# A change to a kernel

A Trainium2 kernel in raw Bass. Each change is traced through the code before it is run; then its result is given, and at the end why.

## The inputs

The reference program's inputs, by name, type and shape:

~~~text
x: float32 [6250, 256]
src: int32 [100000]
dst: int32 [100000]
L0_gnn_W: float32 [8, 256, 32]
L0_gnn_a_src: float32 [8, 32, 1]
L0_gnn_a_dst: float32 [8, 32, 1]
L0_ffn_gate_w: float32 [256, 16]
L0_ffn_gate_b: float32 [16]
L0_ffn_w1: float32 [16, 256, 512]
L0_ffn_b1: float32 [16, 512]
L0_ffn_w2: float32 [16, 512, 256]
L0_ffn_b2: float32 [16, 256]
L0_ffn_gamma: float32 [256]
L0_ffn_beta: float32 [256]
~~~

## The kernel

This version passes the check below. Parts that the changes do not touch are left out, as marked.

~~~python
from contextlib import ExitStack
import concourse.bass as bass
from concourse import mybir
from concourse.alu_op_type import AluOpType as ALU
ACT = mybir.ActivationFunctionType
AXIS_FREE = mybir.AxisListType.X
F32 = mybir.dt.float32
I32 = mybir.dt.int32
U32 = mybir.dt.uint32
P = 128
NODES = 6250
EDGES = 100000
HEADS, F_IN, F_OUT = 8, 256, 32
EXPERTS, HIDDEN, TOP_K = 16, 512, 2
LN_EPS = 1e-5
SUM_EPS = 1e-10
SLOPE = 0.2
FAR_BELOW = -1e30
EXP_TOP = 80.0
TILES = -(-NODES // P)
LAST_ROWS = NODES - (TILES - 1) * P
CHUNKS = -(-EDGES // P)
GROUP = 8
GROUPS = -(-(CHUNKS + TILES - 1) // GROUP)
STEPS = GROUPS * GROUP
STEP_BLOCKS = -(-STEPS // P)
ROW = F_IN + HEADS
AD = HEADS + 1
BATCH = 7
BATCHES = TILES // BATCH
SLOT_TILES = (NODES * TOP_K + EXPERTS * (P - 1)) // P
BLOCKS = EXPERTS * TILES
NO_ROW = 1 << 20
KC = F_IN // P
FC = HIDDEN // P
assert TILES % BATCH == 0 and SLOT_TILES <= P and ROW <= 512
class Marks:
    def __init__(self):
        self.at = {}
    def put(self, name, sem, value):
        assert name not in self.at, name
        self.at[name] = (sem, value)
class Queue:
    def __init__(self, marks, sem):
        self.marks, self.sem, self.count, self.items = marks, sem, 0, []
    def do(self, emit, name=None):
        if name is not None:
            self.count += 1
            self.marks.put(name, self.sem, self.count)
        self.items.append(("do", emit, self.sem if name is not None else None))
    def dma(self, emit, counter, name):
        counter[1] += 16
        if name is not None:
            self.marks.put(name, counter[0], counter[1])
        self.items.append(("dma", emit, counter[0]))
    def wait(self, *names):
        for name in names:
            self.items.append(("wait", name, None))
    def emit(self, eng):
        passed = {}
        for kind, what, sem in self.items:
            if kind == "wait":
                s, value = self.marks.at[what]
                if passed.get(s.name, 0) < value:
                    eng.wait_ge(s, value)
                    passed[s.name] = value
            else:
                ins = what(eng)
                if sem is not None:
                    ins.then_inc(sem, 16 if kind == "dma" else 1)
def build_program(nc, x, src, dst, w_gnn, a_src, a_dst, gate_w, gate_b, w1, b1, w2, b2, gamma, beta, out):
    ctx = ExitStack()
    with ctx:
        ctx.enter_context(nc.allow_non_contiguous_dma(reason="one dst per chunk, few and small"))
        def sb(name, shape, dt=F32):
            return ctx.enter_context(nc.sbuf_tensor(name, shape, dt))
        def dram(name, shape, dt=F32):
            return nc.dram_tensor(name, shape, dt, kind="Internal").ap()
        def sem(name):
            return ctx.enter_context(nc.semaphore(name))
        def counter(name):
            return [sem(name), 0]
        node_rows = dram("node_rows", [TILES * P, ROW])
# ... lines 84 to 87 left out
        src_pad = dram("src_pad", [CHUNKS * P], I32)
        dst_pad = dram("dst_pad", [CHUNKS * P], I32)
# ... lines 90 to 95 left out
        w1_sb = region0[:, :]
        w2_sb = region1[:, :]
        acc = region1[:, 0:TILES * ROW]
        acc_t = acc.rearrange("p (t c) -> p t c", c=ROW)
        over_chunks = region1[:, 0:10 * CHUNKS].rearrange("p (n c) -> p n c", c=CHUNKS)
        first_bc, delta_bc, iota_chunk, junk = [over_chunks[:, n, :] for n in range(4)]
# ... lines 102 to 105 left out
        def next_behind(parts, width):
            nonlocal behind
            behind += width
            return region1[0:parts, behind - width:behind]
        rows_i = next_behind(P, 4 * P).rearrange("p (s m) -> p s m", m=P).bitcast(I32)
        rows_f = next_behind(P, 4 * P).rearrange("p (s m) -> p s m", m=P)
# ... lines 112 to 116 left out
        dloc = region3[:, 0:STEPS]
        src_idx = region3[:, STEPS:2 * STEPS].bitcast(U32)
# ... lines 119 to 122 left out
        cut = [0, TILES * EXPERTS, TILES * 8, TILES * 8, (TILES + 1) * EXPERTS]
# ... lines 124 to 131 left out
        ident = sb("ident", [P, P])
        before = sb("before", [P, P])
        ones = sb("ones", [P, P])
        kcol_i = sb("kcol_i", [P, STEP_BLOCKS], I32)
        kcol = sb("kcol", [P, STEP_BLOCKS])
        step_c = sb("step_c", [P, STEP_BLOCKS])
        step_ci = sb("step_ci", [P, STEP_BLOCKS], U32)
        step_d = sb("step_d", [P, STEP_BLOCKS])
        step_t = sb("step_t", [P, STEP_BLOCKS])
        step_t128 = sb("step_t128", [P, STEP_BLOCKS])
        step_tc = sb("step_tc", [P, STEP_BLOCKS])
        tile_row = sb("tile_row", [1, STEP_BLOCKS * P], I32)
        tfirst = sb("tfirst", [1, GROUPS])
# ... lines 145 to 194 left out
        bank = [ctx.enter_context(nc.psum_tensor(f"bank{i}", [P, 512], F32)) for i in range(8)]
        marks = Marks()
        V = Queue(marks, sem("vector_done"))
        S = Queue(marks, sem("scalar_done"))
        T = Queue(marks, sem("tensor_done"))
        G = Queue(marks, sem("pool_done"))
        D = Queue(marks, sem("sync_done"))
        def copy_s(out_, in_):
            return lambda e: e.activation(out_, in_, ACT.Copy)
        ld = {n: counter(f"ld_{n}") for n in ("dstcopy", "srccopy", "ends", "wg", "gate", "b1")}
# ... lines 205 to 262 left out
        V.do(lambda e: e.tensor_copy(iota_col[:, :], iota_col_i[:, :]))
        V.do(lambda e: e.tensor_copy(kcol[:, :], kcol_i[:, :]))
        V.do(lambda e: e.tensor_copy(iota_chunk, junk.bitcast(I32)), "iota_f")
        V.wait("iota_f")
        V.do(lambda e: e.tensor_scalar(ident[:, :], iota_row[:, :], iota_col[:, :], None, ALU.is_equal))
        V.do(lambda e: e.tensor_scalar(before[:, :], iota_row[:, :], iota_col[:, :], None, ALU.is_gt))
        V.do(lambda e: e.memset(ones[:, :], 1.0), "consts")
        V.do(lambda e: e.tensor_scalar(row_ok[:, :], iota_col[:, :], float(LAST_ROWS), None, ALU.is_lt))
        V.do(lambda e: e.memset(tile_base[:, :, HEADS:AD], 1.0))
        V.do(lambda e: e.memset(neg_max[:, 0:1], -FAR_BELOW))
# ... lines 273 to 280 left out
        V.do(lambda e: e.scalar_tensor_tensor(row_b[:, :], row_b[:, :], 1.0, row_a[:, :], ALU.add,
                                              ALU.subtract), "t2")
        V.wait("t2")
        V.do(lambda e: e.tensor_tensor_scan(row_c[:, :], row_d[:, :], row_b[:, :], 0.0, ALU.mult, ALU.add),
             "t3")
        V.wait("t3")
        V.do(lambda e: e.tensor_tensor(row_c[:, :], row_c[:, :], row_b[:, :], ALU.subtract), "t4")
        V.wait("t4")
        V.do(lambda e: e.tensor_tensor(row_d[:, :], row_a[:, :], row_c[:, :], ALU.subtract), "t5")
        T.wait("consts", "t5")
        for n, row in enumerate((row_c, row_d)):
            for b in range(2):
                lo, hi = b * 512, min(CHUNKS, b * 512 + 512)
                T.do(lambda e, n=n, b=b, row=row, lo=lo, hi=hi: e.matmul(
                    bank[2 * n + b][:, 0:hi - lo], ones[0:1, :], row[:, lo:hi], start=True, stop=True),
                    ("chunk_bc", n, b))
        for n, to in enumerate((first_bc, delta_bc)):
            for b in range(2):
                lo, hi = b * 512, min(CHUNKS, b * 512 + 512)
                S.wait(("chunk_bc", n, b))
                S.do(copy_s(to[:, lo:hi], bank[2 * n + b][:, 0:hi - lo]), ("chunk_sb", n, b))
        V.wait(("chunk_sb", 1, 1))
        for b in range(STEP_BLOCKS):
            V.do(lambda e, b=b: e.tensor_scalar(junk, first_bc, kcol[:, b:b + 1], 0.0, ALU.is_le, ALU.add,
                                                accum_out=step_c[:, b:b + 1]), ("count", b))
            V.wait(("count", b))
        V.do(lambda e: e.tensor_scalar(step_c[:, :], step_c[:, :], -1.0, None, ALU.add), "step_c")
        V.wait("step_c")
        V.do(lambda e: e.tensor_copy(step_ci[:, :], step_c[:, :]), "step_ci")
        for b in range(STEP_BLOCKS):
            V.do(lambda e, b=b: e.scalar_tensor_tensor(junk, iota_chunk, step_c[:, b:b + 1], delta_bc,
                                                       ALU.is_equal, ALU.mult,
                                                       accum_out=step_d[:, b:b + 1]), ("delta", b))
            V.wait(("delta", b))
        V.do(lambda e: e.tensor_tensor(step_t[:, :], step_d[:, :], kcol[:, :], ALU.add), "step_t")
        V.wait("step_t")
        V.do(lambda e: e.tensor_scalar(step_t128[:, :], step_t[:, :], float(P), None, ALU.mult))
        V.do(lambda e: e.tensor_scalar(step_tc[:, :], step_t[:, :], float(TILES - 1), None, ALU.min), "step_tc")
        T.wait("step_tc", ("chunk_sb", 1, 1))
        for n, col in enumerate((step_tc, step_t)):
            for b in range(STEP_BLOCKS):
                T.do(lambda e, n=n, b=b, col=col: e.transpose(
                    bank[2 * n + b // 4][0:1, (b % 4) * P:(b % 4 + 1) * P], col[:, b:b + 1], ident[:, :]),
                    ("tile_tr", n, b))
        V.wait(("tile_tr", 0, STEP_BLOCKS - 1))
        V.do(lambda e: e.tensor_copy(tile_row[:, 0:512], bank[0][0:1, :]))
        V.do(lambda e: e.tensor_copy(tile_row[:, 512:STEP_BLOCKS * P], bank[1][0:1, 0:STEP_BLOCKS * P - 512]),
             "tile_row")
        V.wait(("tile_tr", 1, STEP_BLOCKS - 1))
        half = 512 // GROUP
        V.do(lambda e: e.tensor_copy(tfirst[:, 0:half], bank[2][0:1, 0:512:GROUP]))
        V.do(lambda e: e.tensor_copy(tfirst[:, half:GROUPS], bank[3][0:1, 0:(GROUPS - half) * GROUP:GROUP]),
             "tfirst")
        rows_d = [counter(f"rows_dma{i}") for i in range(4)]
        for b in range(STEP_BLOCKS):
            if b == 0:
                G.wait("step_ci", "src_pad", "dst_pad")
            for n, table in enumerate((src_pad, dst_pad)):
                slot = 2 * (b % 2) + n
                if b >= 2:
                    G.wait(("rows_f", b - 2, n))
                G.dma(lambda e, b=b, slot=slot, table=table: e.indirect_dma_start(
                    rows_i[:, slot, :], None, table.rearrange("(c e) -> c e", e=P),
                    bass.IndirectOffsetOnAxis(step_ci[:, b:b + 1], 0)), rows_d[slot], ("rows", b, n))
        G.wait(("delta", STEP_BLOCKS - 1), "tfirst", ("chunk_bc", 1, 1), "table0")
        G.do(lambda e: e.memset(acc, 0.0), "acc0")
        for b in range(STEP_BLOCKS):
            for n in range(2):
                slot = 2 * (b % 2) + n
                V.wait(("rows", b, n))
                if b >= 2:
                    V.wait(("rows_tr", b - 2, n))
                if n == 0:
                    V.do(lambda e, slot=slot: e.tensor_copy(rows_f[:, slot, :], rows_i[:, slot, :]),
                         ("rows_f", b, n))
                else:
                    V.do(lambda e, slot=slot, b=b: e.tensor_scalar(
                        rows_f[:, slot, :], rows_i[:, slot, :], step_t128[:, b:b + 1], None, ALU.subtract),
                        ("rows_f", b, n))
                T.wait(("rows_f", b, n))
                if b >= 2:
                    T.wait(("rows_sb", b - 2, n))
                elif b == 0:
                    T.wait("tfirst")
                T.do(lambda e, slot=slot: e.transpose(bank[slot][:, 0:P], rows_f[:, slot, :], ident[:, :]),
                     ("rows_tr", b, n))
                w = min(P, STEPS - b * P)
                to = (src_idx, dloc)[n][:, b * P:b * P + w]
                S.wait(("rows_tr", b, n))
                S.do(copy_s(to, bank[slot][:, 0:w]), ("rows_sb", b, n))
        tmp_a = region2[:, 7 * 1024:7 * 1024 + F_IN]
        for c in range(KC):
            for n in range(2):
                V.wait("wg")
                V.do(lambda e, c=c, n=n: e.tensor_tensor(tmp_a, w_cat[:, c, 0:F_IN], a_bc[:, n, :], ALU.mult),
                     ("wa", c, n))
                V.wait(("wa", c, n))
# ... lines 378 to 383 left out
        s_buf = region2[:, 2048:3072].rearrange("p (s f) -> p s f", f=F_IN)
        h_buf = region2[:, 3072:3072 + 8 * ROW].rearrange("p (s c) -> p s c", c=ROW)
        h_out = [counter(f"h_out{i}") for i in range(2)]
        s_out = [counter(f"s_out{i}") for i in range(4)]
        def var_plus_eps(tag, t0, n):
            V.wait((tag, "aggr", t0 + n - 1))
            V.do(lambda e: e.tensor_scalar(var_eps[:, t0:t0 + n], mean_var[:, t0:t0 + n, 1], LN_EPS, None,
                                           ALU.add), (tag, "var_eps", t0))
        def root(tag, t0, n):
            S.wait((tag, "var_eps", t0))
            S.do(lambda e: e.activation(std[:, t0:t0 + n], var_eps[:, t0:t0 + n], ACT.Sqrt), (tag, "std", t0))
        def var_std(tag, t0, n):
            var_plus_eps(tag, t0, n)
            root(tag, t0, n)
        def inv_std(tag, t0, n, rstd=rstd):
            V.wait((tag, "std", t0))
            V.do(lambda e: e.reciprocal(rstd[:, t0:t0 + n], std[:, t0:t0 + n]), (tag, "rstd", t0))
        def rstd_of(tag, t0, n):
            var_std(tag, t0, n)
            inv_std(tag, t0, n)
        def stats_of(tag, t, tile_ap):
            k = t % BATCH
            V.do(lambda e: e.bn_stats(stats[:, k, :], tile_ap), (tag, "stats", t))
            V.wait((tag, "stats", t))
            V.do(lambda e: e.bn_aggr(mean_var[:, t, :], stats[:, k, :]), (tag, "aggr", t))
        def many_stats(tag, t0, tile_ap):
            for t in range(t0, t0 + BATCH + 1):
                if t < t0 + BATCH:
                    V.do(lambda e, t=t: e.bn_stats(stats[:, t % BATCH, :], tile_ap(t)), (tag, "stats", t))
                if t > t0:
                    V.wait((tag, "stats", t - 1))
                    V.do(lambda e, t=t: e.bn_aggr(mean_var[:, t - 1, :], stats[:, (t - 1) % BATCH, :]),
                         (tag, "aggr", t - 1))
        H_GROUP = 4
        def a_stats(q):
            V.wait(("x", q))
            many_stats("A", q * BATCH, lambda t: x_all[:, t, :])
            rstd_of("A", q * BATCH, BATCH)
        a_stats(0)
        T.wait(("w_cat", KC - 1, 1))
        for t in range(TILES):
            q, s4 = t // BATCH, t % 4
            if t % BATCH == 3 and q + 1 < BATCHES:
                a_stats(q + 1)
            if t >= 4:
                V.wait(("A_tr", t - 4), ("A_s", t - 4))
            V.wait(("A", "rstd", q * BATCH))
            V.do(lambda e, t=t, s4=s4: e.tensor_scalar(
                xn_buf[:, s4, :], x_all[:, t, :], mean_var[:, t, 0:1], rstd[:, t:t + 1], ALU.subtract,
                ALU.mult), ("A_xn", t))
            G.wait(("A_xn", t))
            if t >= 4:
                G.wait(("s_out", t - 4))
            G.do(lambda e, t=t, s4=s4: e.tensor_tensor(s_buf[:, s4, :], x_all[:, t, :], xn_buf[:, s4, :],
                                                       ALU.add), ("A_s", t))
            D.wait(("A_s", t))
            D.dma(lambda e, t=t, s4=s4: e.dma_start(x_plus_xn[t * P:(t + 1) * P, :], s_buf[:, s4, :]),
                  s_out[s4], ("s_out", t))
            T.wait(("A_xn", t))
            if t == 0:
                T.wait(("rows_sb", STEP_BLOCKS - 1, 1))
            if t >= 2:
                T.wait(("A_xt", t - 2))
            for c in range(KC):
                T.do(lambda e, t=t, c=c, s4=s4: e.transpose(
                    bank[t % 2][:, c * P:(c + 1) * P], xn_buf[:, s4, c * P:(c + 1) * P], ident[:, :]),
                    ("A_tr", t) if c == KC - 1 else None)
            S.wait(("A_tr", t))
            if t >= 4:
                S.wait(("A_mm", t - 4))
            S.do(copy_s(xt_buf[:, s4, :], bank[t % 2][:, 0:F_IN]), ("A_xt", t))
            def a_matmul(t):
                s4 = t % 4
                T.wait(("A_xt", t))
                if t >= 2:
                    T.wait(("A_h", t - 2), ("A_ad", t - 2))
                for c in range(KC):
                    T.do(lambda e, t=t, c=c, s4=s4: e.matmul(
                        bank[2 + t % 2][:, 0:ROW + HEADS], xt_buf[:, s4, c * P:(c + 1) * P], w_cat[:, c, :],
                        start=(c == 0), stop=(c == KC - 1)), ("A_mm", t) if c == KC - 1 else None)
                s8 = t % 8
                S.wait(("A_mm", t))
                if t >= 8 and t % H_GROUP == 0:
                    S.wait(("h_out", t // H_GROUP - 2))
                S.do(copy_s(h_buf[:, s8, :], bank[2 + t % 2][:, 0:ROW]), ("A_h", t))
                S.do(copy_s(tile_base[:, t, 0:HEADS], bank[2 + t % 2][:, ROW:ROW + HEADS]), ("A_ad", t))
                if t % H_GROUP == H_GROUP - 1 or t == TILES - 1:
                    g = t // H_GROUP
                    n = t % H_GROUP + 1
                    D.wait(("A_h", t))
                    D.dma(lambda e, g=g, n=n: e.dma_start(
                        node_rows[g * H_GROUP * P:(g * H_GROUP + n) * P, :].rearrange("(t p) c -> p t c", p=P),
                        h_buf[:, (g % 2) * H_GROUP:(g % 2) * H_GROUP + n, :]), h_out[g % 2], ("h_out", g))
            if t >= 1:
                a_matmul(t - 1)
        a_matmul(TILES - 1)
        H_OUTS = (TILES - 1) // H_GROUP + 1
        T.wait("b1", ("A_h", TILES - 1), ("A_ad", TILES - 1))
        for f in range(FC):
            T.do(lambda e, f=f: e.transpose(bank[7][:, f * EXPERTS:(f + 1) * EXPERTS],
                                            b1_rows[:, f * P:(f + 1) * P], ident[0:EXPERTS, 0:EXPERTS]),
                 ("b1_tr", f))
        S.wait(("b1_tr", FC - 1))
        S.do(copy_s(b1_col[:, :, :].rearrange("p c e -> p (c e)"), bank[7][:, 0:FC * EXPERTS]), "b1_col")
        w1_ld = counter("ld_w1")
        D.wait(("A_xn", TILES - 1), ("A_s", TILES - 1))
        for e0 in range(0, EXPERTS, 4):
            for c in range(KC):
                D.dma(lambda e, e0=e0, c=c: e.dma_start(
                    w1_sb.rearrange("p (x c f) -> p x c f", c=KC, f=HIDDEN)[:, e0:e0 + 4, c, :],
                    w1[e0:e0 + 4, c * P:(c + 1) * P, :].rearrange("x p f -> p x f")), w1_ld,
                    "w1" if e0 + 4 == EXPERTS and c == KC - 1 else None)
        slot_at = [region2[:, i * GROUP * ROW:(i + 1) * GROUP * ROW] for i in range(3)]
        fourth = TILES * ROW + 8 * P
        slot_at.append(region1[:, fourth:fourth + GROUP * ROW])
        gathered = [v.rearrange("p (j c) -> p j c", c=ROW) for v in slot_at]
        SLOTS = len(gathered)
        row_in = [counter(f"row_in{i}") for i in range(SLOTS)]
        for g in range(GROUPS):
            if g == 0:
                for i in (H_OUTS - 2, H_OUTS - 1):
                    G.wait(("h_out", i))
                G.wait(("rows_sb", STEP_BLOCKS - 1, 0))
                for t in range(TILES - 4, TILES):
                    G.wait(("s_out", t))
# ... lines 509 to 511 left out
            if g >= SLOTS:
                G.wait(("agg", g - SLOTS, GROUP - 1))
            for j in range(GROUP):
                k = g * GROUP + j
                G.dma(lambda e, g=g, j=j, k=k: e.indirect_dma_start(
                    gathered[g % SLOTS][:, j, :], None, node_rows,
                    bass.IndirectOffsetOnAxis(src_idx[:, k:k + 1], 0)), row_in[g % SLOTS],
                    ("row_in", g) if j == GROUP - 1 else None)
        TR_BANKS, Z_BANKS, M_BANK, AGG_BANKS = (0, 1), (2, 3), 4, (5, 6, 7)
        def b_onehot(g, js):
            if g >= GROUPS:
                return
            if g == 0:
                V.wait(("rows_sb", STEP_BLOCKS - 1, 1))
            if g >= 3:
                V.wait(("agg", g - 3, GROUP - 1))
            for j in js:
                k = g * GROUP + j
                V.do(lambda e, g=g, j=j, k=k: e.tensor_scalar(
                    onehot[:, (g % 3) * GROUP + j, :], iota_row[:, :], dloc[:, k:k + 1], None, ALU.is_equal),
                    ("onehot", g, j) if j % 4 == 3 else None)
        def b_transposes(g, halves=(0, 1)):
            for half in halves:
                T.wait(("onehot", g, half * 4 + 3))
                if g >= 1:
                    T.wait(("oh_t", g - 1, half))
                for j in range(half * 4, half * 4 + 4):
                    T.do(lambda e, g=g, j=j, half=half: e.transpose(
                        bank[TR_BANKS[half]][:, (j % 4) * P:(j % 4 + 1) * P],
                        onehot[:, (g % 3) * GROUP + j, :], ident[:, :]),
                        ("oh_tr", g, half) if j % 4 == 3 else None)
                S.wait(("oh_tr", g, half))
                if g >= 1:
                    S.wait(("ad_mm", g - 1))
                S.do(copy_s(onehot_t[:, half * 4:half * 4 + 4, :].rearrange("p s m -> p (s m)"),
                            bank[TR_BANKS[half]][:, :]), ("oh_t", g, half))
        def b_attn_dst(g):
            T.wait(("oh_t", g, 1))
            if g == 0:
                T.wait("tile_row", "inits", ("A_ad", TILES - 1))
            if g >= 2:
                T.wait(("z_add", g - 2), ("cap", g - 2))
            def emit(e, g=g):
                _, tiles = nc.values_load_multi_w_load_instructions(
                    tile_row[0:1, g * GROUP:(g + 1) * GROUP], engines=[mybir.EngineType.PE], min_val=0,
                    max_val=TILES - 1, skip_runtime_bounds_check_because="the value was clamped on chip")
                flat = tile_base[:, :, :].rearrange("p t c -> p (t c)")
                for j in range(GROUP):
                    ins = e.matmul(bank[Z_BANKS[g % 2]][:, j * AD:(j + 1) * AD], onehot_t[:, j, :],
                                   flat[:, bass.ds(tiles[j] * AD, AD)], start=True, stop=True)
                return ins
            T.do(emit, ("ad_mm", g))
            S.wait(("ad_mm", g))
            if g >= 2:
                S.wait(("z_cap", g - 2))
            S.do(lambda e, g=g: e.activation(
                cap[:, g % 2, :],
                bank[Z_BANKS[g % 2]][:, 0:GROUP * AD].rearrange("p (j c) -> p j c", c=AD)[:, :, HEADS],
                ACT.Copy, bias=FAR_BELOW, scale=-2.0 * FAR_BELOW), ("cap", g))
# ... lines 571 to 592 left out
        def b_max_tr(g):
            T.wait(("zmax", g))
            if g >= 1:
                T.wait(("gmax", g - 1))
            T.do(lambda e: e.transpose(bank[M_BANK][0:1, 0:P], zmax[:, g % 2:g % 2 + 1], ident[:, :]),
                 ("max_tr", g))
        def b_max(g):
            V.wait(("max_tr", g))
            V.do(lambda e: e.tensor_reduce(gmax[:, g % 2:g % 2 + 1], bank[M_BANK][0:1, 0:P], AXIS_FREE,
                                           ALU.max), ("gmax", g))
            V.wait(("gmax", g))
            V.do(lambda e: e.tensor_tensor(run_max[:, g + 1:g + 2], run_max[:, g:g + 1],
                                           gmax[:, g % 2:g % 2 + 1], ALU.max), ("run_max", g))
        def b_max_bc(g):
            T.wait(("run_max", g))
            if g >= 1:
                T.wait(("neg_max", g - 1))
            T.do(lambda e: e.matmul(bank[M_BANK][:, P + 8:P + 9], ones[0:1, :], run_max[:, g + 1:g + 2],
                                    start=True, stop=True), ("max_bc", g))
        def b_exp(g):
            S.wait(("max_bc", g))
            S.do(lambda e: e.activation(neg_max[:, g + 1:g + 2], bank[M_BANK][:, P + 8:P + 9], ACT.Copy,
                                        scale=-1.0), ("neg_max", g))
            S.wait(("neg_max", g), ("z_cap", g))
            S.do(lambda e: e.activation(gathered[g % SLOTS][:, :, F_IN:ROW], z[:, g % 2, :, :], ACT.Exp,
                                        bias=neg_max[:, g + 1:g + 2]), ("p", g))
            S.do(lambda e: e.activation(fall[:, g:g + 1], neg_max[:, g:g + 1], ACT.Exp, scale=-1.0,
                                        bias=neg_max[:, g + 1:g + 2]), ("fall", g))
        def b_weigh(g, quarter):
            V.wait(("p", g))
            js = slice(quarter * 2, quarter * 2 + 2)
            hv = gathered[g % SLOTS][:, js, 0:F_IN].rearrange("p j (h o) -> p j h o", o=F_OUT)
            pv = gathered[g % SLOTS][:, js, F_IN:ROW].unsqueeze(3).broadcast_to([P, 2, HEADS, F_OUT])
            V.do(lambda e: e.tensor_tensor(hv, hv, pv, ALU.mult), ("weigh", g, quarter))
        def b_aggregate(g, js):
            for j in js:
                k = g * GROUP + j
                T.wait(("weigh", g, j // 2))
                if k >= 3:
                    T.wait(("add", (k - 3) // GROUP, (k - 3) % GROUP))
                T.do(lambda e, g=g, j=j, k=k: e.matmul(
                    bank[AGG_BANKS[k % 3]][:, 0:ROW], onehot[:, (g % 3) * GROUP + j, :],
                    gathered[g % SLOTS][:, j, :], start=True, stop=True), ("agg", g, j))
        add_tiles = {}
        def b_add_tiles(g):
            def load(e):
                _, add_tiles[g] = nc.values_load_multi_w_load_instructions(
                    tile_row[0:1, g * GROUP:(g + 1) * GROUP], engines=[mybir.EngineType.DVE], min_val=0,
                    max_val=TILES - 1, skip_runtime_bounds_check_because="the value was clamped on chip")
            if g == 0:
                V.wait("acc0", "tile_row")
            V.do(load)
        def b_add(g, j):
            k = g * GROUP + j
            if j == 0:
                V.wait(("fall", g))
            V.wait(("agg", g, j))
            if k >= 1:
                V.wait(("add", (k - 1) // GROUP, (k - 1) % GROUP))
            def emit(e):
                rows = acc[:, bass.ds(add_tiles[g][j] * ROW, ROW)]
                new = bank[AGG_BANKS[k % 3]][:, 0:ROW]
                if j == 0:
                    return e.scalar_tensor_tensor(rows, rows, fall[:, g:g + 1], new, ALU.mult, ALU.add)
                return e.tensor_tensor(rows, rows, new, ALU.add)
            V.do(emit, ("add", g, j))
        b_onehot(0, range(GROUP))
        b_transposes(0)
        b_attn_dst(0)
        for g in range(GROUPS + 1):
            now, last, more = g < GROUPS, g >= 1, g + 1 < GROUPS
            if last:
                b_add_tiles(g - 1)
            if now:
                b_logits(g)
            for j in range(GROUP):
                if last:
                    b_add(g - 1, j)
                if j < 4:
                    b_onehot(g + 1, (4 + j,))
                if now and j == 1:
                    b_max(g)
                if now and j >= 4:
                    b_weigh(g, j - 4)
            if last:
# ... lines 678 to 689 left out
            if more:
                b_transposes(g + 1, (1,))
            if last:
                b_aggregate(g - 1, range(6, GROUP))
            if more:
                b_attn_dst(g + 1)
        LAST = ("add", GROUPS - 1, GROUP - 1)
        T.wait("tfirst", LAST)
        T.do(lambda e: e.matmul(bank[0][:, 0:GROUPS], ones[0:1, :], tfirst[:, :], start=True, stop=True),
             "tfirst_bc")
        V.wait("tfirst_bc", ("neg_max", GROUPS - 1))
        V.do(lambda e: e.tensor_scalar(late[:, :], bank[0][:, 0:GROUPS], iota_col[:, :], -FAR_BELOW,
                                       ALU.is_gt, ALU.mult), "late")
        V.wait("late")
        V.do(lambda e: e.tensor_tensor(late[:, :], late[:, :], neg_max[:, 1:GROUPS + 1], ALU.add), "late2")
        V.wait("late2")
        V.do(lambda e: e.tensor_reduce(late_min[:, :], late[:, :], AXIS_FREE, ALU.min), "late_min")
        V.wait("late_min")
        V.do(lambda e: e.tensor_scalar(late_min[:, :], late_min[:, :], neg_max[:, GROUPS:GROUPS + 1], EXP_TOP,
                                       ALU.subtract, ALU.min), "late3")
        S.wait("late3")
        S.do(lambda e: e.activation(late_min[:, :], late_min[:, :], ACT.Exp), "late4")
        T.wait("late4", "late")
        T.do(lambda e: e.transpose(bank[0][0:1, 0:P], late_min[:, :], ident[:, :]), "eps_tr")
        V.wait("eps_tr")
        V.do(lambda e: e.tensor_scalar(eps_row[:, :], bank[0][0:1, 0:P], SUM_EPS, None, ALU.mult), "eps_row")
        T.wait("eps_row")
        T.do(lambda e: e.matmul(bank[1][:, 0:TILES], ones[0:1, :], eps_row[:, 0:TILES], start=True, stop=True),
             "eps_bc")
        V.wait("eps_bc")
        V.do(lambda e: e.tensor_copy(eps_bc[:, :], bank[1][:, 0:TILES]), "eps")
        V.do(lambda e: e.tensor_scalar(base[:, 0, :], iota_row[:, 0:EXPERTS], float(TILES * P), None, ALU.mult),
             "base0")
        s_all = region2[:, 0:2 * BATCH * F_IN].rearrange("p (s t f) -> p s t f", s=2, f=F_IN)
        y_all = region2[:, 2 * BATCH * F_IN:4 * BATCH * F_IN].rearrange("p (s t f) -> p s t f", s=2, f=F_IN)
        yt_buf = region2[:, 4 * BATCH * F_IN:4 * BATCH * F_IN + 2 * F_IN].rearrange("p (s f) -> p s f", f=F_IN)
        s_in = [counter(f"s_in{i}") for i in range(2)]
        y_out = [counter(f"y_out{i}") for i in range(2)]
        x1_out = [counter(f"x1_out{i}") for i in range(2)]
        table_dma = counter("table_dma")
        w2_ld = counter("ld_w2")
        w2_at = 0
        def rows_of(table, q):
            return table[q * BATCH * P:(q + 1) * BATCH * P, :].rearrange("(t p) f -> p t f", p=P)
        def c_load(q):
            if q < 2:
                D.wait(("agg", GROUPS - 4 + q, GROUP - 1))
            else:
                D.wait(("x1_out", q - 2), ("C_y0", (q - 1) * BATCH - 1))
            D.dma(lambda e: e.dma_start(s_all[:, q % 2, :, :], rows_of(x_plus_xn, q)), s_in[q % 2], ("s_in", q))
# ... lines 740 to 763 left out
        def c_shift(q):
            t0 = q * BATCH
            inv_std("C", t0, BATCH)
            V.wait(("C", "rstd", t0))
            V.do(lambda e: e.scalar_tensor_tensor(shift[:, t0:t0 + BATCH], mean_var[:, t0:t0 + BATCH, 0], -1.0,
                                                  rstd[:, t0:t0 + BATCH], ALU.mult, ALU.mult), ("C_shift", q))
# ... lines 770 to 869 left out
        def c_scatter(q):
            G.wait(("C_pos", q), "table0", "dest")
            for t in range(q * BATCH, (q + 1) * BATCH):
                rows = P if t < TILES - 1 else LAST_ROWS
                for k in range(TOP_K):
                    G.dma(lambda e, t=t, k=k, rows=rows: e.indirect_dma_start(
                        slot_table, bass.IndirectOffsetOnAxis(pos_i[0:rows, k, t:t + 1], 0),
                        dest_i[0:rows, t, k:k + 1], None), table_dma,
                        ("table", t) if k == TOP_K - 1 else None)
        def c_w2(q):
            nonlocal w2_at
            done = BATCH * (q + 1)
            while w2_at < EXPERTS and ((w2_at + 1) * FC * F_IN <= done * ROW or done == TILES):
                x_ = w2_at
                D.dma(lambda e, x_=x_: e.dma_start(
                    w2_sb.rearrange("p (x c f) -> p x c f", c=FC, f=F_IN)[:, x_, :, :],
                    w2[x_, :, :].rearrange("(c p) f -> p c f", p=P)), w2_ld,
                    "w2" if x_ == EXPERTS - 1 else None)
                w2_at += 1
# ... lines 889 to 949 left out
        slots_d = counter("slots_dma")
        G.wait("blk", ("table", TILES - 1))
        G.dma(lambda e: e.indirect_dma_start(slots_i[:, :], None, slot_table.rearrange("(b s) o -> b (s o)", s=P),
                                             bass.IndirectOffsetOnAxis(blk_i[:, :], 0)), slots_d, "slots")
# ... lines 954 to 967 left out
        XG = 4
        at = 0
        def take(n, w):
            nonlocal at
            v = region2[:, at:at + n * w].rearrange("p (s f) -> p s f", f=w)
            at += n * w
            return v
# ... lines 975 to 980 left out
        def d_gather(j):
            if j == 0:
                G.wait("token")
                for q in (BATCHES - 2, BATCHES - 1):
                    G.wait(("y_out", q), ("x1_out", q))
            if j >= XG:
                G.wait(("D_xtr", j - XG))
            G.dma(lambda e: e.indirect_dma_start(xg_buf[:, j % XG, :], None, y0_rows,
                                                 bass.IndirectOffsetOnAxis(token_u[:, j:j + 1], 0)),
                  xg_in[j % XG], ("xg", j))
        def d_scatter(j):
            G.wait(("D_y", j))
            G.dma(lambda e: e.indirect_dma_start(
                choice_rows, bass.IndirectOffsetOnAxis(dest_u[:, j:j + 1], 0), y_buf[:, j % 3, :], None,
                bounds_check=NODES * TOP_K - 1, oob_is_err=False), yb_out[j % 3], ("yb_out", j))
        X_BANKS, HIDT_BANKS, Y_BANKS = (0, 1), (2, 3), (6, 7)
# ... lines 997 to 1011 left out
        def load_experts(queue, use, j):
            if j % GROUP == 0:
                n = min(GROUP, SLOT_TILES - j)
                def load(e):
                    _, experts[use] = nc.values_load_multi_w_load_instructions(
                        expert_row[0:1, j:j + n], engines=[e.engine], min_val=0, max_val=EXPERTS - 1,
                        skip_runtime_bounds_check_because="the value was clamped on chip")
                if j == 0:
                    queue.wait("expert_row")
                queue.do(load)
        def d_weights(j):
            if j == 0:
                V.wait("w1")
            if j >= 2:
                V.wait(("D_l1", j - 2))
            load_experts(V, "weights", j)
            def emit(e):
                x_ = experts["weights"][j % GROUP]
                return e.tensor_copy(w1_buf[:, j % 2, :],
                                     flat_w1[:, bass.ds(x_ * (KC * HIDDEN), KC * HIDDEN)])
            V.do(emit, ("D_w1", j))
# ... lines 1033 to 1049 left out
            def emit_s(e):
                x_ = experts["b1"][j % GROUP]
                flat_b1 = b1_col[:, :, :].rearrange("p c e -> p (c e)")
                for f in range(FC):
                    ins = e.activation(hidt_buf[:, j % 2, f * P:(f + 1) * P],
                                       bank[HIDT_BANKS[j % 2]][:, f * P:(f + 1) * P], ACT.Relu,
                                       bias=flat_b1[:, bass.ds(x_ + f * EXPERTS, 1)])
                return ins
# ... lines 1058 to 1065 left out
            def emit(e):
                x_ = experts["w2"][j % GROUP]
                for f in range(FC):
                    ins = e.matmul(bank[Y_BANKS[j % 2]][:, 0:F_IN], hidt_buf[:, j % 2, f * P:(f + 1) * P],
                                   flat_w2[:, bass.ds(x_ * (FC * F_IN) + f * F_IN, F_IN)],
                                   start=(f == 0), stop=(f == FC - 1))
                return ins
# ... lines 1073 to 1079 left out
            def emit_y(e):
                x_ = experts["b2"][j % GROUP]
                return e.tensor_tensor(y_buf[:, j % 3, :], bank[Y_BANKS[j % 2]][:, 0:F_IN],
                                       b2_bc[:, bass.ds(x_ * F_IN, F_IN)], ALU.add)
# ... lines 1084 to 1101 left out
        E_TILES = (2, 5, 7, 7, 7, 7, 7, 5, 2)
        assert sum(E_TILES) == TILES and max(E_TILES) <= BATCH
        e_first = [sum(E_TILES[:i]) for i in range(len(E_TILES))]
        E_SLOTS = 4
# ... lines 1106 to 1113 left out
        def e_load_x1(i):
            t0, n, s = e_first[i], E_TILES[i], i % E_SLOTS
            if i == 0:
                D.wait(("D_w1", SLOT_TILES - 1))
            if i == 2:
                D.wait(("D_l2", SLOT_TILES - 1))
            if i >= E_SLOTS:
                D.wait(("out", i - E_SLOTS))
            D.dma(lambda e: e.dma_start(e_x1[s][:, 0:n, :], x1_rows[t0 * P:(t0 + n) * P, :].rearrange(
                "(t p) f -> p t f", p=P)), e_x1in[s], ("e_x1", i))
# ... lines 1124 to 1142 left out
        def e_shift(i):
            t0, n = e_first[i], E_TILES[i]
            inv_std("E", t0, n, rstd_y)
            V.wait(("E", "rstd", t0))
            V.do(lambda e: e.scalar_tensor_tensor(
                shift_y[:, t0:t0 + n], mean_var[:, t0:t0 + n, 0], -1.0, rstd_y[:, t0:t0 + n],
                ALU.mult, ALU.mult), ("E_shift", i))
        def e_y0(i):
            t0, n, s = e_first[i], E_TILES[i], i % E_SLOTS
            S.wait(("e_x1", i))
            for k in range(n):
                t = t0 + k
                S.do(lambda e, k=k, t=t: e.activation(e_y[s][:, k, :], e_x1[s][:, k, :], ACT.Identity,
                                                      bias=shift[:, t:t + 1], scale=rstd[:, t:t + 1]),
                     ("E_y0", t))
# ... lines 1158 to 1187 left out
        def on_pe(k):
            return k % 2 == 0
# ... lines 1190 to 1195 left out
            def to_out(k):
                t = t0 + k
                if on_pe(k):
                    S.wait(("E_mm", t))
                    S.do(copy_s(e_x1[s][:, k, :], pe_bank[t][:, 0:F_IN]), ("E_out", t))
# ... lines 1201 to 1241 left out
        LAST_E = len(E_TILES) - 1
# ... lines 1243 to 1268 left out
        def _(eng):
            D.emit(eng)
        @block.scalar
        def _(eng):
            S.emit(eng)
        @block.gpsimd
        def _(eng):
            G.emit(eng)
        @block.tensor
        def _(eng):
            T.emit(eng)
        @block.vector
        def _(eng):
            V.emit(eng)
_INS = ["x", "src", "dst", "L0_gnn_W", "L0_gnn_a_src", "L0_gnn_a_dst", "L0_ffn_gate_w", "L0_ffn_gate_b",
        "L0_ffn_w1", "L0_ffn_b1", "L0_ffn_w2", "L0_ffn_b2", "L0_ffn_gamma", "L0_ffn_beta"]
def kernel(**inputs):
# ... lines 1286 to 1291 left out
    for name in _INS:
        a = _np.ascontiguousarray(inputs[name])
        arrays[f"in_{name}"] = a
        args.append(nc.dram_tensor(f"in_{name}", a.shape, _mybir.dt.from_np(a.dtype), kind="ExternalInput").ap())
    args.append(nc.dram_tensor("out", (NODES, F_IN), _mybir.dt.float32, kind="ExternalOutput").ap())
# ... lines 1297 to 1300 left out
~~~

## The check

Each version is built for the chip and then run in the instruction-level simulator with its race detector on. The run must end, and the outputs must be finite and agree with the reference within bounds. A version can fail by a data race, a semaphore race, a deadlock, NaN or inf, wrong values, a read of memory that it has not written, or a refusal by the build. The simulator fills memory that was never written with NaN and refuses most reads of bytes that still belong to an earlier tile.

## Change 1, to the kernel above

~~~diff
--- before.py
+++ after.py
@@ -292,82 +292,90 @@
             for b in range(2):
                 lo, hi = b * 512, min(CHUNKS, b * 512 + 512)
                 T.do(lambda e, n=n, b=b, row=row, lo=lo, hi=hi: e.matmul(
-                    bank[2 * n + b][:, 0:hi - lo], ones[0:1, :], row[:, lo:hi], start=True, stop=True),
+                    bank[4 + 2 * n + b][:, 0:hi - lo], ones[0:1, :], row[:, lo:hi], start=True, stop=True),
                     ("chunk_bc", n, b))
         for n, to in enumerate((first_bc, delta_bc)):
             for b in range(2):
                 lo, hi = b * 512, min(CHUNKS, b * 512 + 512)
                 S.wait(("chunk_bc", n, b))
-                S.do(copy_s(to[:, lo:hi], bank[2 * n + b][:, 0:hi - lo]), ("chunk_sb", n, b))
-        V.wait(("chunk_sb", 1, 1))
-        for b in range(STEP_BLOCKS):
-            V.do(lambda e, b=b: e.tensor_scalar(junk, first_bc, kcol[:, b:b + 1], 0.0, ALU.is_le, ALU.add,
-                                                accum_out=step_c[:, b:b + 1]), ("count", b))
-            V.wait(("count", b))
-        V.do(lambda e: e.tensor_scalar(step_c[:, :], step_c[:, :], -1.0, None, ALU.add), "step_c")
-        V.wait("step_c")
-        V.do(lambda e: e.tensor_copy(step_ci[:, :], step_c[:, :]), "step_ci")
-        for b in range(STEP_BLOCKS):
-            V.do(lambda e, b=b: e.scalar_tensor_tensor(junk, iota_chunk, step_c[:, b:b + 1], delta_bc,
-                                                       ALU.is_equal, ALU.mult,
-                                                       accum_out=step_d[:, b:b + 1]), ("delta", b))
-            V.wait(("delta", b))
-        V.do(lambda e: e.tensor_tensor(step_t[:, :], step_d[:, :], kcol[:, :], ALU.add), "step_t")
-        V.wait("step_t")
-        V.do(lambda e: e.tensor_scalar(step_t128[:, :], step_t[:, :], float(P), None, ALU.mult))
-        V.do(lambda e: e.tensor_scalar(step_tc[:, :], step_t[:, :], float(TILES - 1), None, ALU.min), "step_tc")
-        T.wait("step_tc", ("chunk_sb", 1, 1))
-        for n, col in enumerate((step_tc, step_t)):
+                S.do(copy_s(to[:, lo:hi], bank[4 + 2 * n + b][:, 0:hi - lo]), ("chunk_sb", n, b))
+        def step_tables():
+            V.wait(("chunk_sb", 1, 1))
             for b in range(STEP_BLOCKS):
-                T.do(lambda e, n=n, b=b, col=col: e.transpose(
-                    bank[2 * n + b // 4][0:1, (b % 4) * P:(b % 4 + 1) * P], col[:, b:b + 1], ident[:, :]),
-                    ("tile_tr", n, b))
-        V.wait(("tile_tr", 0, STEP_BLOCKS - 1))
-        V.do(lambda e: e.tensor_copy(tile_row[:, 0:512], bank[0][0:1, :]))
-        V.do(lambda e: e.tensor_copy(tile_row[:, 512:STEP_BLOCKS * P], bank[1][0:1, 0:STEP_BLOCKS * P - 512]),
-             "tile_row")
-        V.wait(("tile_tr", 1, STEP_BLOCKS - 1))
-        half = 512 // GROUP
-        V.do(lambda e: e.tensor_copy(tfirst[:, 0:half], bank[2][0:1, 0:512:GROUP]))
-        V.do(lambda e: e.tensor_copy(tfirst[:, half:GROUPS], bank[3][0:1, 0:(GROUPS - half) * GROUP:GROUP]),
-             "tfirst")
-        rows_d = [counter(f"rows_dma{i}") for i in range(4)]
-        for b in range(STEP_BLOCKS):
-            if b == 0:
-                G.wait("step_ci", "src_pad", "dst_pad")
-            for n, table in enumerate((src_pad, dst_pad)):
-                slot = 2 * (b % 2) + n
-                if b >= 2:
-                    G.wait(("rows_f", b - 2, n))
-                G.dma(lambda e, b=b, slot=slot, table=table: e.indirect_dma_start(
-                    rows_i[:, slot, :], None, table.rearrange("(c e) -> c e", e=P),
-                    bass.IndirectOffsetOnAxis(step_ci[:, b:b + 1], 0)), rows_d[slot], ("rows", b, n))
-        G.wait(("delta", STEP_BLOCKS - 1), "tfirst", ("chunk_bc", 1, 1), "table0")
-        G.do(lambda e: e.memset(acc, 0.0), "acc0")
-        for b in range(STEP_BLOCKS):
-            for n in range(2):
-                slot = 2 * (b % 2) + n
-                V.wait(("rows", b, n))
-                if b >= 2:
-                    V.wait(("rows_tr", b - 2, n))
-                if n == 0:
-                    V.do(lambda e, slot=slot: e.tensor_copy(rows_f[:, slot, :], rows_i[:, slot, :]),
-                         ("rows_f", b, n))
-                else:
-                    V.do(lambda e, slot=slot, b=b: e.tensor_scalar(
-                        rows_f[:, slot, :], rows_i[:, slot, :], step_t128[:, b:b + 1], None, ALU.subtract),
-                        ("rows_f", b, n))
-                T.wait(("rows_f", b, n))
-                if b >= 2:
-                    T.wait(("rows_sb", b - 2, n))
-                elif b == 0:
-                    T.wait("tfirst")
-                T.do(lambda e, slot=slot: e.transpose(bank[slot][:, 0:P], rows_f[:, slot, :], ident[:, :]),
-                     ("rows_tr", b, n))
-                w = min(P, STEPS - b * P)
-                to = (src_idx, dloc)[n][:, b * P:b * P + w]
-                S.wait(("rows_tr", b, n))
-                S.do(copy_s(to, bank[slot][:, 0:w]), ("rows_sb", b, n))
+                V.do(lambda e, b=b: e.tensor_scalar(junk, first_bc, kcol[:, b:b + 1], 0.0, ALU.is_le, ALU.add,
+                                                    accum_out=step_c[:, b:b + 1]), ("count", b))
+                V.wait(("count", b))
+                yield
+            V.do(lambda e: e.tensor_scalar(step_c[:, :], step_c[:, :], -1.0, None, ALU.add), "step_c")
+            V.wait("step_c")
+            V.do(lambda e: e.tensor_copy(step_ci[:, :], step_c[:, :]), "step_ci")
+            for b in range(STEP_BLOCKS):
+                V.do(lambda e, b=b: e.scalar_tensor_tensor(junk, iota_chunk, step_c[:, b:b + 1], delta_bc,
+                                                           ALU.is_equal, ALU.mult,
+                                                           accum_out=step_d[:, b:b + 1]), ("delta", b))
+                V.wait(("delta", b))
+                yield
+            V.do(lambda e: e.tensor_tensor(step_t[:, :], step_d[:, :], kcol[:, :], ALU.add), "step_t")
+            V.wait("step_t")
+            V.do(lambda e: e.tensor_scalar(step_t128[:, :], step_t[:, :], float(P), None, ALU.mult))
+            V.do(lambda e: e.tensor_scalar(step_tc[:, :], step_t[:, :], float(TILES - 1), None, ALU.min), "step_tc")
+            T.wait("step_tc", ("chunk_sb", 1, 1))
+            for n, col in enumerate((step_tc, step_t)):
+                for b in range(STEP_BLOCKS):
+                    T.do(lambda e, n=n, b=b, col=col: e.transpose(
+                        bank[4 + 2 * n + b // 4][0:1, (b % 4) * P:(b % 4 + 1) * P], col[:, b:b + 1], ident[:, :]),
+                        ("tile_tr", n, b))
+            V.wait(("tile_tr", 0, STEP_BLOCKS - 1))
+            V.do(lambda e: e.tensor_copy(tile_row[:, 0:512], bank[4][0:1, :]))
+            V.do(lambda e: e.tensor_copy(tile_row[:, 512:STEP_BLOCKS * P], bank[5][0:1, 0:STEP_BLOCKS * P - 512]),
+                 "tile_row")
+            V.wait(("tile_tr", 1, STEP_BLOCKS - 1))
+            half = 512 // GROUP
+            V.do(lambda e: e.tensor_copy(tfirst[:, 0:half], bank[6][0:1, 0:512:GROUP]))
+            V.do(lambda e: e.tensor_copy(tfirst[:, half:GROUPS], bank[7][0:1, 0:(GROUPS - half) * GROUP:GROUP]),
+                 "tfirst")
+            yield
+            rows_d = [counter(f"rows_dma{i}") for i in range(4)]
+            def fetch(b):
+                if b == 0:
+                    G.wait("step_ci", "src_pad", "dst_pad")
+                for n, table in enumerate((src_pad, dst_pad)):
+                    slot = 2 * (b % 2) + n
+                    if b >= 2:
+                        G.wait(("rows_f", b - 2, n))
+                    G.dma(lambda e, b=b, slot=slot, table=table: e.indirect_dma_start(
+                        rows_i[:, slot, :], None, table.rearrange("(c e) -> c e", e=P),
+                        bass.IndirectOffsetOnAxis(step_ci[:, b:b + 1], 0)), rows_d[slot], ("rows", b, n))
+            fetch(0)
+            fetch(1)
+            yield
+            for b in range(STEP_BLOCKS):
+                for n in range(2):
+                    slot = 2 * (b % 2) + n
+                    V.wait(("rows", b, n))
+                    if b >= 2:
+                        V.wait(("rows_tr", b - 2, n))
+                    if n == 0:
+                        V.do(lambda e, slot=slot: e.tensor_copy(rows_f[:, slot, :], rows_i[:, slot, :]),
+                             ("rows_f", b, n))
+                    else:
+                        V.do(lambda e, slot=slot, b=b: e.tensor_scalar(
+                            rows_f[:, slot, :], rows_i[:, slot, :], step_t128[:, b:b + 1], None, ALU.subtract),
+                            ("rows_f", b, n))
+                    T.wait(("rows_f", b, n))
+                    if b >= 2:
+                        T.wait(("rows_sb", b - 2, n))
+                    elif b == 0:
+                        T.wait("tfirst")
+                    T.do(lambda e, slot=slot: e.transpose(bank[4 + slot][:, 0:P], rows_f[:, slot, :],
+                                                          ident[:, :]), ("rows_tr", b, n))
+                    w = min(P, STEPS - b * P)
+                    to = (src_idx, dloc)[n][:, b * P:b * P + w]
+                    S.wait(("rows_tr", b, n))
+                    S.do(copy_s(to, bank[4 + slot][:, 0:w]), ("rows_sb", b, n))
+                if b + 2 < STEP_BLOCKS:
+                    fetch(b + 2)
+                yield
         tmp_a = region2[:, 7 * 1024:7 * 1024 + F_IN]
         for c in range(KC):
             for n in range(2):
@@ -421,8 +429,18 @@
             rstd_of("A", q * BATCH, BATCH)
         a_stats(0)
         T.wait(("w_cat", KC - 1, 1))
+        tables = step_tables()
+        blanked = 0
         for t in range(TILES):
             q, s4 = t // BATCH, t % 4
+            next(tables, None)
+            if ("tfirst" in marks.at) and t % 3 == 0 and blanked < TILES:
+                n = min(7, TILES - blanked)
+                if blanked == 0:
+                    G.wait(("delta", STEP_BLOCKS - 1), "tfirst", "table0")
+                G.do(lambda e, lo=blanked * ROW, hi=(blanked + n) * ROW: e.memset(acc[:, lo:hi], 0.0),
+                     ("acc0", blanked))
+                blanked += n
             if t % BATCH == 3 and q + 1 < BATCHES:
                 a_stats(q + 1)
             if t >= 4:
@@ -440,8 +458,6 @@
             D.dma(lambda e, t=t, s4=s4: e.dma_start(x_plus_xn[t * P:(t + 1) * P, :], s_buf[:, s4, :]),
                   s_out[s4], ("s_out", t))
             T.wait(("A_xn", t))
-            if t == 0:
-                T.wait(("rows_sb", STEP_BLOCKS - 1, 1))
             if t >= 2:
                 T.wait(("A_xt", t - 2))
             for c in range(KC):
@@ -477,6 +493,8 @@
             if t >= 1:
                 a_matmul(t - 1)
         a_matmul(TILES - 1)
+        assert blanked == TILES and next(tables, "end") == "end"
+        marks.put("acc0", *marks.at[("acc0", TILES - 7)])
         H_OUTS = (TILES - 1) // H_GROUP + 1
         T.wait("b1", ("A_h", TILES - 1), ("A_ad", TILES - 1))
         for f in range(FC):
@@ -485,14 +503,6 @@
                  ("b1_tr", f))
         S.wait(("b1_tr", FC - 1))
         S.do(copy_s(b1_col[:, :, :].rearrange("p c e -> p (c e)"), bank[7][:, 0:FC * EXPERTS]), "b1_col")
-        w1_ld = counter("ld_w1")
-        D.wait(("A_xn", TILES - 1), ("A_s", TILES - 1))
-        for e0 in range(0, EXPERTS, 4):
-            for c in range(KC):
-                D.dma(lambda e, e0=e0, c=c: e.dma_start(
-                    w1_sb.rearrange("p (x c f) -> p x c f", c=KC, f=HIDDEN)[:, e0:e0 + 4, c, :],
-                    w1[e0:e0 + 4, c * P:(c + 1) * P, :].rearrange("x p f -> p x f")), w1_ld,
-                    "w1" if e0 + 4 == EXPERTS and c == KC - 1 else None)
         slot_at = [region2[:, i * GROUP * ROW:(i + 1) * GROUP * ROW] for i in range(3)]
         fourth = TILES * ROW + 8 * P
         slot_at.append(region1[:, fourth:fourth + GROUP * ROW])
@@ -656,6 +666,15 @@
                     return e.scalar_tensor_tensor(rows, rows, fall[:, g:g + 1], new, ALU.mult, ALU.add)
                 return e.tensor_tensor(rows, rows, new, ALU.add)
             V.do(emit, ("add", g, j))
+        w1_ld = counter("ld_w1")
+        def load_w1(part):
+            e0, c = part // KC * 4, part % KC
+            if part == 0:
+                D.wait(("A_xn", TILES - 1), ("A_s", TILES - 1))
+            D.dma(lambda e: e.dma_start(
+                w1_sb.rearrange("p (x c f) -> p x c f", c=KC, f=HIDDEN)[:, e0:e0 + 4, c, :],
+                w1[e0:e0 + 4, c * P:(c + 1) * P, :].rearrange("x p f -> p x f")), w1_ld,
+                "w1" if e0 + 4 == EXPERTS and c == KC - 1 else None)
         b_onehot(0, range(GROUP))
         b_transposes(0)
         b_attn_dst(0)
@@ -693,6 +712,9 @@
                 b_aggregate(g - 1, range(6, GROUP))
             if more:
                 b_attn_dst(g + 1)
+            if g % 8 == 7 and g // 8 < EXPERTS // 4 * KC:
+                D.wait(("agg", g - 1, GROUP - 1))
+                load_w1(g // 8)
         LAST = ("add", GROUPS - 1, GROUP - 1)
         T.wait("tfirst", LAST)
         T.do(lambda e: e.matmul(bank[0][:, 0:GROUPS], ones[0:1, :], tfirst[:, :], start=True, stop=True),
~~~

### Trace

**Step 1. The hunks, in order.**
- `chunk_bc` and `chunk_sb` move from banks 0–3 to banks 4–7.
- The step-table block becomes the generator `step_tables()`. It uses banks 4–7, and `fetch(b)` splits the row DMAs on the four `rows_dma` counters. The whole-`acc` memset goes, with its G waits.
- The `for t` loop of phase A calls `next(tables, None)` and memsets `acc` in pieces of 7 tiles on G.
- `T.wait(("rows_sb", STEP_BLOCKS - 1, 1))` at t = 0 goes.
- After the loop there is an assert, and `"acc0"` becomes an alias of `("acc0", TILES - 7)`.
- The `w1` loads leave their place before phase B for `load_w1(part)`, called inside the phase B loop on D with counter `ld_w1`.

**Step 2. Constants and the generator's trips.**
TILES = 49, CHUNKS = 782, GROUPS = ceil(830/8) = 104, STEPS = 832, STEP_BLOCKS = 7, ROW = 264.

The yields fall as follows:
- t = 0..6: `count` 0..6.
- t = 7..13: `delta` 0..6, with `step_c` and `step_ci` at t = 7.
- t = 14: `step_t` through `tfirst`.
- t = 15: `fetch(0)` and `fetch(1)`.
- t = 16..22: row blocks 0..6.
- t = 23: the generator ends.

With 49 tiles it is exhausted well before the assert, so `next(tables, "end") == "end"` holds. The emitting lambdas bind `b`, `n`, `slot` and `col` as defaults, and `copy_s(to, ...)` is evaluated when queued. `half` is fixed before its lambda runs. No late binding remains.

**Step 3. The blanking pieces.**
`"tfirst" in marks.at` is true from t = 14 on. Trips with t % 3 == 0 are 15, 18, 21, 24, 27, 30, 33, giving `blanked` = 0, 7, ..., 42, each with n = 7. After t = 33 it is 49. The pieces cover columns 0..12935, the whole of `acc`. `marks.at[("acc0", 42)]` exists for the alias, and its value on the G semaphore needs all earlier named G operations to have incremented too. `V.wait("acc0", "tile_row")` therefore covers all seven pieces.

**Step 4. Does a memset overwrite live chunk tables?**
`over_chunks` is region1 columns 0..7819, inside `acc`. Its readers and writers include `count`, `delta`, `chunk_sb` and the T reads of `row_c` and `row_d`, if those lie there; their definitions are left out.

The first piece waits on `("delta", 6)`, `"tfirst"` and `"table0"`. The wait on `("chunk_bc", 1, 1)` is dropped. V passed `("chunk_sb", 1, 1)` before `count`, and S did that copy after `S.wait(("chunk_bc", 1, 1))`. The order is transitive through `delta`. Later pieces follow on G behind that wait. `rows_i` and `rows_f` come from `next_behind`; the later `fourth = TILES * ROW + 8 * P` is consistent with their 8*P columns lying just past `acc`.

**Step 5. Could phase A write into the now longer-lived chunk tables?**
In the earlier version the zeroed `acc` had no wait on any phase A operation, yet phase B needs it zero. A phase A buffer within `acc` would have spoiled those zeros, so columns 0..12935 hold none. The same reasoning covers `src_idx` and `dloc`: they were written before phase A and read after it. `rows_f` against `xn_buf` and `xt_buf` is less certain, since their definitions are left out; `next_behind` hands out disjoint ranges, and nothing printed makes them overlap.

**Step 6. PSUM banks.**
Phase A uses banks 0,1 (`A_tr`) and 2,3 (`a_matmul`). The tables use 4..7, so removing the t = 0 wait leaves no shared bank.

Within 4..7:
- `tile_tr` waits for `("chunk_sb", 1, 1)`, the last S read of the broadcasts.
- Banks 4,5 are read by V after `("tile_tr", 0, 6)`, while T may be writing 6,7, which are different banks.
- Row block 0 waits for `"tfirst"`, V's last read of all four.
- Block 2 reuses banks 4,5 after `("rows_sb", 0, n)`, and block 6 after `("rows_sb", 4, n)`.

The Trainium skill says two engines in one bank and quadrant collide; each pair here has a semaphore between.

Afterwards `b1_tr` writes bank 7 behind `T.wait("b1", ("A_h", 48), ...)`. `A_h` 48 is a later count on the same S semaphore than every `rows_sb`, so bank 7's last table read (block 5, n = 1) is over. Bank 4 for `max_tr` and 5..7 for `agg` come after the same T wait. The left-out setup lines could touch 4..7, but no printed line does.

**Step 7. Can the interleaved queues lock up?**
At t = 14, V waits for `tile_tr`. T stands behind `a_matmul(12)`, which needs `A_xt` 12 and `A_h`/`A_ad` 10 from S. Those need `A_mm` 8 and 10, `A_tr` 12 and earlier `h_out`, all from earlier trips. No dependency returns to V's trip 14.

At t = 15, G queues both fetches, then the memset (needing `tfirst`), then `A_s` 15. At t = 16, V waits for `("rows", 0, 0)`, already ahead on G. `fetch(2)` then waits for `rows_f` of block 0 and precedes `A_s` 16. At t = 18, V waits for `("rows", 2, n)`, queued at t = 16, and for `rows_tr` of block 0. At t = 22, block 6 uses the fetch queued at t = 20. `b + 2 < 7` gives fetches 2..6, each once. No cycle.

**Step 8. Row buffers and semaphores.**
`fetch(b+2)` overwrites a `rows_i` slot only after `rows_f` of block b read it, and that reader itself waited for the DMA. Each `rows_dma` counter therefore has one DMA in flight. V rewrites `rows_f` after `rows_tr` of block b−2. `step_t128` is unnamed, but V's later wait on `tile_tr` goes through `T.wait("step_tc", ...)`, a later V count. The row reads follow that.

**Step 9. The `w1` loads.**
Trips g = 7, 15, ..., 63 call parts 0..7. Part 0 gives e0 = 0, c = 0; part 7 gives e0 = 12, c = 1 and names `"w1"` at 128. All eight pieces are issued once.

D waits for `("agg", g-1, 7)`, queued in that same trip by `b_aggregate(g - 1, range(6, GROUP))`. The first part keeps the waits on `A_xn` and `A_s` 48 before overwriting region0. `c_load(0)` comes later on D and waits for `agg` of group 100, so no load blocks anything phase B awaits in the printed lines. `V.wait("w1")` wants the full total, so shared-counter intermediate values do not matter.

**Step 10. Operands and phase B readers.**
The G memset writes SBUF, not PSUM. Gathers keep `("rows_sb", 6, 0)`, one-hots keep `("rows_sb", 6, 1)`, and `b_attn_dst` keeps `"tile_row"`. All are now later in the queues but still waited on.

**Step 11. Forecast.**
No fault was followed to its end. The riskiest new access is the piecewise memset over the chunk tables while the table work is spread through phase A. It is closed by `G.wait(("delta", STEP_BLOCKS - 1), "tfirst", "table0")`. The residual doubt is an alias or a bank 4–7 user in left-out lines. The version is expected to pass.

Verdict before the run: it passes the check (chance of passing: 84 in 100).

### Result

The version passed the check.

## Why change 1 passed

A near version deadlocked:

~~~text
DeadlockException: Deadlock detected!
simulate(): machine quiescent with 50 timeline(s) still parked — deadlock:
  core 0 I-107: parked on SemWait { wait: SyncWait { sync_type: semaphore, id: 103, ant_name: Some("pool_done"), wait_mode: sem_ge_imm, wait_value: Some(21), wait_reg: None }, receive_overhead_ns: 0 }
  core 0 I-26595: parked on SemWait { wait: SyncWait { sync_type: semaphore, id: 103, ant_name: Some("pool_done"), wait_mode: sem_ge_imm, wait_value: Some(21), wait_reg: None }, receive_overhead_ns: 7 }
[cut]
~~~

From that version to this one:

~~~diff
--- before.py
+++ after.py
@@ -337,5 +337,5 @@
             yield
             rows_d = [counter(f"rows_dma{i}") for i in range(4)]
-            for b in range(STEP_BLOCKS):
+            def fetch(b):
                 if b == 0:
                     G.wait("step_ci", "src_pad", "dst_pad")
@@ -347,4 +347,7 @@
                         rows_i[:, slot, :], None, table.rearrange("(c e) -> c e", e=P),
                         bass.IndirectOffsetOnAxis(step_ci[:, b:b + 1], 0)), rows_d[slot], ("rows", b, n))
+            fetch(0)
+            fetch(1)
+            yield
             for b in range(STEP_BLOCKS):
                 for n in range(2):
@@ -365,11 +368,13 @@
                     elif b == 0:
                         T.wait("tfirst")
-                    T.do(lambda e, slot=slot: e.transpose(bank[4 + slot][:, 0:P], rows_f[:, slot, :], ident[:, :]),
-                         ("rows_tr", b, n))
+                    T.do(lambda e, slot=slot: e.transpose(bank[4 + slot][:, 0:P], rows_f[:, slot, :],
+                                                          ident[:, :]), ("rows_tr", b, n))
                     w = min(P, STEPS - b * P)
                     to = (src_idx, dloc)[n][:, b * P:b * P + w]
                     S.wait(("rows_tr", b, n))
                     S.do(copy_s(to, bank[4 + slot][:, 0:w]), ("rows_sb", b, n))
-                    yield
+                if b + 2 < STEP_BLOCKS:
+                    fetch(b + 2)
+                yield
         tmp_a = region2[:, 7 * 1024:7 * 1024 + F_IN]
         for c in range(KC):
~~~

The place where it could most easily have broken is the Pool queue in the middle of phase A: it carries the row fetches and also each `A_s`, which Vector needs four tiles later.

In the near version all seven fetches were queued at t = 15, ahead of `A_s` 15, and one (block, n) was transposed per trip. `rows_f` (2, 1) therefore reached Vector only at t = 20. The fetch of block 4, n = 1, stood on Pool at `G.wait(("rows_f", b - 2, n))` for it. At t = 19 Vector waited `("A_s", t - 4)`, which is `A_s` 15, behind that fetch: a cycle. The message shows two waits on `pool_done` >= 21 among 50 parked. It does not name the operation; likely it is `A_s` 15, since left-out Pool marks hide the count.

Here only `fetch(0)` and `fetch(1)`, which have no `rows_f` wait, come at t = 15. `fetch(b + 2)` is queued after the trip has put `rows_f` (b, 0) and (b, 1) on Vector, ahead of that trip's `A_s` wait. Pool then waits only for Vector work already queued in the same trip. The deciding rule comes from the code: `Queue.emit` issues each engine's items in order, so a wait may not stand ahead of work its own producer needs.

The trace in hindsight. Step 7 decided it: "`fetch(2)` then waits for `rows_f` of block 0 and precedes `A_s` 16" places the Pool waits against Vector's order. The recount agrees: block b is handled at t = 16 + b, block 6 at t = 22 with its fetch from t = 20. Step 7 did not spell out Vector's wait on `A_s` of four tiles back, which is what closes the cycle in the near version. Steps 4, 5 and 6 leaned partly on left-out definitions and setup lines. The pass settles for the simulator that no left-out alias or user of banks 4–7 collided in this run; it settles nothing about the chip.

To carry over. When a block of work is spread over the trips of a loop, list for each in-order queue the waits it meets before the item another engine needs, and check that each awaited operation is queued on its producer ahead of that producer's own wait on this queue.
